# A change to a kernel

A Trainium2 kernel in raw Bass. Each change is traced through the code before it is run; then its result is given, and at the end why.

## The inputs

From the reference program:

~~~python
kernel_name = 'mk_sandwich_d2_jaxref_r4_233af0'
~~~

The reference program's inputs, by name, type and shape:

~~~text
L0_attn_u: float32 [8, 1024, 256]
L0_attn_in_w: float32 [256, 768]
L0_attn_in_b: float32 [768]
L0_attn_short_w: float32 [768, 3]
L0_attn_short_b: float32 [768]
L0_attn_mlp_w1: float32 [3, 64]
L0_attn_mlp_b1: float32 [64]
L0_attn_mlp_w2: float32 [64, 64]
L0_attn_mlp_b2: float32 [64]
L0_attn_mlp_w3: float32 [64, 64]
L0_attn_mlp_b3: float32 [64]
L0_attn_mlp_wo: float32 [64, 256]
L0_attn_freq: float32 [1, 64]
L0_attn_filt_bias: float32 [256]
L0_attn_out_w: float32 [256, 256]
L0_attn_out_b: float32 [256]
L0_ffn_W_r: float32 [256, 256]
L0_ffn_W_k: float32 [256, 256]
L0_ffn_W_v: float32 [256, 256]
L0_ffn_mu_r: float32 [256]
L0_ffn_mu_k: float32 [256]
L1_attn_ln1_g: float32 [256]
L1_attn_ln1_b: float32 [256]
L1_attn_wq: float32 [256, 256]
L1_attn_wk: float32 [256, 256]
L1_attn_wv: float32 [256, 256]
L1_attn_wo: float32 [256, 256]
L1_attn_ln2_g: float32 [256]
L1_attn_ln2_b: float32 [256]
L1_attn_cms_w1: float32 [3, 256, 1024]
L1_attn_cms_b1: float32 [3, 1024]
L1_attn_cms_w2: float32 [3, 1024, 256]
L1_attn_cms_b2: float32 [3, 256]
L1_ffn_gate_w1: float32 [256, 256]
L1_ffn_gate_b1: float32 [256]
L1_ffn_gate_w2: float32 [8, 256]
L1_ffn_gate_b2: float32 [8]
L1_ffn_W1: float32 [1024, 256]
L1_ffn_b1: float32 [1024]
L1_ffn_W2: float32 [256, 1024]
L1_ffn_b2: float32 [256]
L1_ffn_TW1: float32 [8, 1024, 256]
L1_ffn_Tb1: float32 [8, 1024]
L1_ffn_TW2: float32 [8, 256, 1024]
L1_ffn_Tb2: float32 [8, 256]
~~~

## The kernel

This version passes the check below. Parts that the changes do not touch are left out, as marked.

~~~python
from contextlib import ExitStack
import numpy as np
import concourse.bass as bass
from concourse import mybir
P = 128
EPS = 1e-5
F32 = mybir.dt.float32
F32R = mybir.dt.float32r
ALU = mybir.AluOpType
ACT = mybir.ActivationFunctionType
BATCH, SEQ, D = 8, 1024, 256
TOKENS = BATCH * SEQ
DH = D // P
BLK = 512
NBLK = TOKENS // BLK
TT = BLK // P
def wait(eng, sem, value):
    if isinstance(value, int) and value <= 0:
        return
    eng.wait_ge(sem, value)
# ... lines 21 to 29 left out
def after(p, par):
    return (p, 1) if par == 0 else (p + 1, 0)
def before(p, par):
    return (p, 0) if par == 1 else (p - 1, 1)
def three_pass(pe, out, w, x, start, stop):
    (w_hi, w_lo), (x_hi, x_lo) = w, x
    pe.matmul(out, w_lo, x_hi, start=start, stop=False)
    pe.matmul(out, w_hi, x_lo, start=False, stop=False)
    return pe.matmul(out, w_hi, x_hi, start=False, stop=stop)
class Phase:
# ... lines 40 to 46 left out
    def sb(self, name, shape, dt=F32):
        return self.ctx.enter_context(self.nc.sbuf_tensor(f"{self.name}_{name}", shape, dt))
    def ps(self, name, shape, dt=F32):
        return self.ctx.enter_context(self.nc.psum_tensor(f"{self.name}_{name}", shape, dt))
    def sem(self, name):
        self.sems.append(self.nc.alloc_semaphore(name=f"{self.name}_{name}"))
        return self.sems[-1]
# ... lines 54 to 57 left out
        ph = Phase(nc, ctx, name)
# ... lines 59 to 93 left out
class Front:
    def __init__(self, ph, x_dram, ident, in_place=False):
        self.ph, self.x_dram, self.ident = ph, x_dram, ident
        self.x = [ph.sb(f"f_x{b}", [P, TT, D]) for b in range(2)]
        self.xn = self.x if in_place else [ph.sb(f"f_xn{b}", [P, TT, D]) for b in range(2)]
# ... lines 99 to 108 left out
        self.xn_done = ph.sem("f_xn")
        self.turned = ph.sem("f_turned")
    def load(self, sp, p, par):
        i = 2 * p + par
        src = self.x_dram[bass.ds(i * BLK, BLK), :].rearrange("(t p) d -> p t d", p=P)
        sp.dma_start(self.x[par][:, :, :], src).then_inc(self.loaded[par], 16)
    def stats(self, dve, p, par):
# ... lines 116 to 126 left out
    def rstd(self, pool, consts, p, par):
        i = 2 * p + par
        pool.wait_ge(self.mv_done, i + 1)
        wait(pool, self.xn_done, i - 1)
        pool.tensor_tensor(self.ve[par][:, :], self.mv[par][:, :, 1], consts["eps"], ALU.add).then_inc(self.ve_done, 1)
        pool.wait_ge(self.ve_done, i + 1)
        pool.tensor_tensor(self.rs[par][:, :], self.ve[par][:, :], consts["mhalf"], ALU.pow).then_inc(self.rs_done, 1)
    def norm(self, dve, p, par):
        i = 2 * p + par
        dve.wait_ge(self.rs_done, i + 1)
        wait(dve, self.turned, i - 1)
        for t in range(TT):
            last = dve.tensor_scalar(self.xn[par][:, t, :], self.x[par][:, t, :], self.mv[par][:, t, 0:1],
                                     self.rs[par][:, t:t + 1], ALU.subtract, ALU.mult)
        last.then_inc(self.xn_done, 1)
    def turn(self, pe, banks, p, par):
        pe.wait_ge(self.xn_done, 2 * p + par + 1)
        for h in range(DH):
            for t in range(TT):
                last = pe.transpose(banks[h][:, t * P:(t + 1) * P], self.xn[par][:, t, h * P:(h + 1) * P],
                                    self.ident[:, :])
        last.then_inc(self.turned, 1)
class Back:
    def __init__(self, ph, front, y_dram):
        self.ph, self.front, self.y_dram = ph, front, y_dram
# ... lines 152 to 166 left out
    def stats(self, dve, z_sem, z_count, p, par):
# ... lines 168 to 178 left out
    def rstd(self, pool, consts, p, par):
        i = 2 * p + par
        pool.wait_ge(self.mv_done, i + 1)
        wait(pool, self.zn_done, i - 1)
        pool.tensor_tensor(self.ve[par][:, :], self.mv[par][:, :, 1], consts["eps"], ALU.add).then_inc(self.ve_done, 1)
        pool.wait_ge(self.ve_done, i + 1)
        pool.tensor_tensor(self.rs[par][:, :], self.ve[par][:, :], consts["mhalf"], ALU.pow).then_inc(self.rs_done, 1)
    def norm(self, dve, p, par):
# ... lines 187 to 193 left out
    def add(self, pool, p, par):
        pool.wait_ge(self.zn_done, 2 * p + par + 1)
        z = self.z[par]
        pool.tensor_tensor(z[:, :, :], z[:, :, :], self.front.x[par][:, :, :], ALU.add).then_inc(self.added, 1)
    def store(self, eng, p, par):
        i = 2 * p + par
        eng.wait_ge(self.added, i + 1)
        dst = self.y_dram[bass.ds(i * BLK, BLK), :].rearrange("(t p) d -> p t d", p=P)
        eng.dma_start(dst, self.z[par][:, :, :]).then_inc(self.stored[par], 16)
    def all_stored(self, eng):
        for s in self.stored:
            eng.wait_ge(s, 16 * NBLK // 2)
def channel_mix(nc, x_dram, y_dram, consts, W_r, W_k, W_v, mu_r, mu_k):
    with ExitStack() as ctx:
        ph = Phase(nc, ctx, "cm")
        wr = ph.pair("wr", [P, DH, D])
        wk = ph.pair("wk", [P, DH, D])
        wv = ph.pair("wv", [P, DH, D])
# ... lines 212 to 217 left out
        front = Front(ph, x_dram, consts["ident"])
# ... lines 219 to 245 left out
        z_done = ph.sem("z")
# ... lines 247 to 251 left out
            def body(p, par, first, last):
                back.store(sp, p, par)
                if not (isinstance(p, int) and p == NBLK // 2 - 1):
                    front.load(sp, p + 1, par)
# ... lines 256 to 280 left out
        def _(act):
            def take(p, par):
# ... lines 283 to 291 left out
            def body(p, par, first, last):
                i = 2 * p + par
                for n, m in enumerate("kr"):
                    act.wait_ge(mix_done, 2 * i + n + 1)
                    wait(act, r_done if m == "r" else k_done, i - 1)
                    act.activation(mixp[m][par][0][:, :, :], mixed[m][par][:, :, :],
                                   ACT.Identity).then_inc(hi_done, 1)
# ... lines 299 to 304 left out
                wait(act, z_done, i)
# ... lines 306 to 310 left out
                act.activation(kap[0][:, :, :], ka[:, :, :], ACT.Identity).then_inc(kahi_done, 1)
# ... lines 312 to 315 left out
        def _(dve):
            front.stats(dve, 0, 0)
            front.norm(dve, 0, 0)
            def body(p, par, first, last):
# ... lines 320 to 352 left out
                last_.then_inc(z_done, 1)
# ... lines 354 to 357 left out
        def _(pe):
            front.turn(pe, pT, 0, 0)
            def body(p, par, first, last):
# ... lines 361 to 372 left out
                for t in range(TT):
                    for k in range(DH):
                        ts = slice(t * P, (t + 1) * P)
# ... lines 376 to 382 left out
                wait(pe, z_done, i)
                for t in range(TT):
                    for k in range(DH):
                        ts = slice(t * P, (t + 1) * P)
                        mm = three_pass(pe, pV[t // 2][:, t % 2, :], (kap[0][:, k, ts], kap[1][:, k, ts]),
                                        (wv[0][:, k, :], wv[1][:, k, :]), k == 0, k == DH - 1)
                mm.then_inc(v_done, 1)
            rounds(pe, NBLK, body)
def make_consts(nc, ctx, ident_d):
    ph = Phase(nc, ctx, "c")
# ... lines 393 to 405 left out
            pool.memset(mhalf[:, :], -0.5).then_inc(made, 1)
            pool.memset(eps[:, :], EPS).then_inc(made, 1)
            pool.memset(one[:, :], 1.0).then_inc(made, 1)
            pool.wait_ge(made, 3)
    return {"ident": ident, "mhalf": mhalf[:, :], "eps": eps[:, :], "one": one[:, :]}
# ... lines 411 to 424 stand in the diff
        kvd = []
        for h in range(DH):
# ... lines 427 to 453 stand in the diff
        q_mm, k_mm, kv_mm = ph.sem("q_mm"), ph.sem("k_mm"), ph.sem("kv_mm")
        q_ev, k_ev, kv_ev = ph.sem("q_ev"), ph.sem("k_ev"), ph.sem("kv_ev")
        s_mm = ph.sem("s_mm")
        s_ev = ph.sem("s_ev")
        m_mm = ph.sem("m_mm")
        m_ev = ph.sem("m_ev")
        y_mm = ph.sem("y_mm")
        y_ev = ph.sem("y_ev")
        yT_mm = ph.sem("yT_mm")
        yhi_done = ph.sem("yhi")
        ylo_done = ph.sem("ylo")
        o_mm = ph.sem("o_mm")
# ... lines 466 to 484 stand in the diff
        def _(pool):
# ... lines 486 to 492 stand in the diff
                    ins.then_inc(small, 1)
# ... lines 494 to 500 stand in the diff
                step(pool.tensor_tensor(t2, t1, var, ALU.mult))
                step(pool.tensor_tensor(a, t2, consts["eps"], ALU.add))
# ... lines 503 to 516 stand in the diff
                for h in range(DH):
                    last_ = act.activation(hf[:, h, :], pA[h][:, :], ACT.Identity, bias=gb[:, 1, h:h + 1],
                                           scale=gb[:, 0, h:h + 1])
                last_.then_inc(hf_done, 1)
# ... lines 521 to 676 stand in the diff
class Hidden:
    def __init__(self, ph):
        self.g = [ph.sb(f"g{n}", [P, BLK]) for n in range(RING)]
        self.gp = [ph.pair(f"gp{n}", [P, BLK]) for n in range(RING)]
        self.pg = [ph.ps(f"pg{n}", [P, BLK]) for n in range(RING)]
        self.mm = ph.sem("hid_mm")
# ... lines 683 to 686 left out
    def up(self, pe, n, f, w, h, waits):
        s = f % RING
        for sem, value in waits:
            wait(pe, sem, value)
        wait(pe, self.g_done, n - RING + 1)
        for k in range(DH):
            mm = three_pass(pe, self.pg[s][:, :], tuple(x[:, k, f * P:(f + 1) * P] for x in w),
                            tuple(x[:, k, :] for x in h), k == 0, k == DH - 1)
# ... lines 695 to 700 left out
    def high(self, act, n, f):
        s = f % RING
        act.wait_ge(self.g_done, n + 1)
        wait(act, self.used, n - RING + 1)
        act.activation(self.gp[s][0][:, :], self.g[s][:, :], ACT.Identity).then_inc(self.hi_done, 1)
    def low(self, dve, n, f):
        s = f % RING
        dve.wait_ge(self.hi_done, n + 1)
        wait(dve, self.used, n - RING + 1)
        dve.tensor_tensor(self.gp[s][1][:, :], self.g[s][:, :], self.gp[s][0][:, :].bitcast(F32),
                          ALU.subtract).then_inc(self.lo_done, 1)
# ... lines 712 to 719 left out
    def down_tokens(self, pe, n, f, w, banks):
        s = f % RING
        pe.wait_ge(self.lo_done, n + 1)
        for t in range(TT):
            out = banks[t // 2][:, (t % 2) * D:(t % 2 + 1) * D]
            ts = slice(t * P, (t + 1) * P)
# ... lines 726 to 733 left out
def gelu_levels(nc, x_dram, n_dram, y_dram, consts, ln_g, ln_b, w1_d, b1_d, w2_d, b2_d, b2row_d):
    with ExitStack() as ctx:
        ph = Phase(nc, ctx, "gl")
        w1 = [ph.pair(f"w1_{l}", [P, DH, HID]) for l in range(LEVELS)]
        w2 = [ph.pair(f"w2_{l}", [P, FT, D]) for l in range(LEVELS)]
        gb = ph.sb("gb", [P, 2, DH])
# ... lines 740 to 751 left out
        front = Front(ph, n_dram, consts["ident"])
        back = Back(ph, front, y_dram)
        back.front = None
        xres = [ph.sb(f"xres{b}", [P, TT, D]) for b in range(2)]
        hf = [ph.sb(f"hf{b}", [P, DH, BLK]) for b in range(2)]
        hp = [ph.pair(f"hp{b}", [P, DH, BLK]) for b in range(2)]
# ... lines 758 to 762 left out
        hf_done = [ph.sem(f"hf{b}") for b in range(2)]
        hhi_done = [ph.sem(f"hhi{b}") for b in range(2)]
        hlo_done = [ph.sem(f"hlo{b}") for b in range(2)]
        z_done = ph.sem("z")
# ... lines 767 to 801 left out
        def _(pool):
            def finish(p, b):
# ... lines 804 to 806 left out
                pool.tensor_tensor(back.z[b][:, :, :], back.z[b][:, :, :], xres[b][:, :, :],
                                   ALU.add).then_inc(back.added, 1)
            for b in range(2):
                front.rstd(pool, consts, 0, b)
            def body(p, first, last):
                if not first:
                    finish(p - 1, 1)
                for b in range(2):
                    pool.wait_ge(front.loaded[b], 16 * (p + 1))
                    back.z_free(pool, p, b)
                    pool.wait_ge(front.xn_done, 2 * p + b + 1)
                    pool.tensor_tensor(back.z[b][:, :, :], front.x[b][:, :, :],
                                       b2row[:, :].unsqueeze(1).broadcast_to([P, TT, D]), ALU.add).then_inc(moved, 1)
# ... lines 820 to 826 left out
        def _(act):
            def take(p, l, b):
# ... lines 829 to 843 left out
                last_.then_inc(hf_done[b], 1)
            def high(p, l, b):
                n = 3 * p + l
                act.wait_ge(hf_done[b], n + 1)
                wait(act, hid.mm, FT * (2 * (3 * p + l - 1) + b + 1))
                act.activation(hp[b][0][:, :, :], hf[b][:, :, :], ACT.Identity).then_inc(hhi_done[b], 1)
# ... lines 850 to 871 left out
        def _(dve):
            def halves(p, l, b):
                n = 3 * p + l
                dve.wait_ge(hf_done[b], n + 1)
# ... lines 876 to 879 left out
            def out(p, b):
# ... lines 881 to 885 left out
                last_.then_inc(z_done, 1)
# ... lines 887 to 956 left out
EXPERTS = 8
GROUP = P // EXPERTS
GROUPS = 2 * D * HID // (GROUP * HID)
def expert_weights(nc, x_dram, consts, shared, mw_dram, tw_d, base_d, gw1_d, gb1_d, gw2_d, gb2_d, esel_d,
                   delta_d, spread_d, tb1_d, b1_d, tb2_d, b2_d):
    mb1, mb2 = shared
    with ExitStack() as ctx:
        ph = Phase(nc, ctx, "eg")
# ... lines 965 to 982 left out
        with ExitStack() as inner:
# ... lines 984 to 996 left out
                def body(p, par, first, last):
                    if not (isinstance(p, int) and p == NBLK // 2 - 1):
                        sp.wait_ge(front.xn_done, 2 * p + par + 1)
                        front.load(sp, p + 1, par)
# ... lines 1001 to 1005 left out
            def _(act):
                def take(p, par):
                    i = 2 * p + par
                    act.wait_ge(front.turned, i + 1)
                    wait(act, g_mm, i - 1)
                    for h in range(DH):
                        last_ = act.activation(xT[par][:, h, :], pT[h][:, :], ACT.Identity)
                    last_.then_inc(xT_done, 1)
# ... lines 1014 to 1029 left out
                def body(p, par, first, last):
                    i = 2 * p + par
                    if not last:
                        front.stats(dve, *after(p, par))
                        front.norm(dve, *after(p, par))
                    dve.wait_ge(summed, i + 1)
                    dve.tensor_copy(hsum[:, bass.ds(i, 1), :], accs[par][:, :].unsqueeze(1)).then_inc(kept, 1)
# ... lines 1037 to 1052 left out
        with ExitStack() as inner:
# ... lines 1054 to 1058 left out
            ones = gp.sb("ones", [EXPERTS, P])
# ... lines 1060 to 1115 left out
            mm_done, ev_act, ev_dve = gp.sem("mm"), gp.sem("ev_act"), gp.sem("ev_dve")
# ... lines 1117 to 1119 left out
                def body(p, par, first, last):
                    i = 2 * p + par
                    wait(sp, mm_done, i - 1)
                    sp.dma_start(tw[par][:, :], tw_d[bass.ds(i * P, P), :]).then_inc(loaded[par], 16)
                    sp.dma_start(base[par][:, :], base_d[bass.ds(i * GROUP, GROUP), :]).then_inc(loaded[par], 16)
# ... lines 1125 to 1127 left out
                def body(p, par, first, last):
                    i = 2 * p + par
                    pool.wait_ge(ev_act, i + 1)
                    pool.wait_ge(ev_dve, i + 1)
                    dst = mw_dram[:, bass.ds(i * GROUP, GROUP), :]
                    pool.dma_start(dst, mw[par][:, :]).then_inc(stored[par], 16)
# ... lines 1134 to 1138 left out
                def body(p, par, first, last):
                    i = 2 * p + par
                    act.wait_ge(mm_done, i + 1)
                    wait(act, stored[par], 16 * p)
                    act.activation(mw[par][:, 0:BLK], pw[2 * par][:, :], ACT.Identity).then_inc(ev_act, 1)
# ... lines 1144 to 1146 left out
                def body(p, par, first, last):
                    i = 2 * p + par
                    dve.wait_ge(mm_done, i + 1)
                    wait(dve, stored[par], 16 * p)
                    dve.tensor_copy(mw[par][:, BLK:HID], pw[2 * par + 1][:, :]).then_inc(ev_dve, 1)
# ... lines 1152 to 1169 left out
        ph = Phase(nc, ctx, "bm")
        front = Front(ph, x_dram, consts["ident"])
# ... lines 1172 to 1174 left out
        hp = [ph.pair(f"hp{b}", [P, DH, BLK]) for b in range(2)]
# ... lines 1176 to 1186 left out
        hf_done, hhi_done, hlo_done = ph.sem("hf"), ph.sem("hhi"), ph.sem("hlo")
        z_done = ph.sem("z")
# ... lines 1189 to 1372 left out
FILT = 64
# ... lines 1374 to 1376 left out
KT = HALF // P
# ... lines 1378 to 1387 left out
        ph = Phase(nc, ctx, "lf")
# ... lines 1389 to 1392 left out
        wo = ph.sb("wo", [FILT, D])
# ... lines 1394 to 1407 left out
        t1 = ph.sb("t1", [P, KT, 5, D])
# ... lines 1409 to 1500 left out
def hyena(nc, x_dram, y_dram, consts, cos_d, sin_d, filter_args, in_w, in_b, sw_d, sb_d, out_w, outb_d):
    with ExitStack() as ctx:
        ph = Phase(nc, ctx, "hy")
# ... lines 1504 to 1510 left out
        wo = ph.pair("wo", [P, DH, D])
# ... lines 1512 to 1519 left out
        front = Front(ph, x_dram, consts["ident"], in_place=True)
        xres = ph.sb("xres", [P, 2 * TT, D])
        hp = [ph.pair(f"hp{b}", [P, DH, BLK]) for b in range(2)]
# ... lines 1523 to 1527 left out
        both = ph.pair("both", [P, 2 * SEQ])
        vT = [x[:, :].rearrange("p (k r c) -> p k r c", k=KT, r=2) for x in both]
        yp = [x[:, :].rearrange("p (h t) -> p h t", h=DH) for x in both]
# ... lines 1531 to 1556 left out
        z_done, st_done, mv_done, ve_done, rs_done = (ph.sem(x) for x in ("z", "st", "mv", "ve", "rs"))
# ... lines 1558 to 1585 left out
        def _(pool):
            front.rstd(pool, consts, 0, 0)
            front.rstd(pool, consts, 0, 1)
            def body(i, first, last):
# ... lines 1590 to 1609 left out
                pool.tensor_tensor(z, z, xres[:, :, :], ALU.add).then_inc(added, 1)
            batches(pool, body)
        @block.scalar
        def _(act):
            def high(i, b):
                act.wait_ge(front.turned, 2 * i + b + 1)
                wait(act, in_mm, 12 * i)
                for h in range(DH):
                    last_ = act.activation(hp[b][0][:, h, :], pF[h][:, :], ACT.Identity)
                last_.then_inc(hhi, 1)
            def project(i):
                for n, (m, _, _) in enumerate(ORDER):
# ... lines 1622 to 1632 left out
                    act.activation(acc[:, :], u[:, 2:SEQ + 2], ACT.Identity, bias=sbias[:, m:m + 1],
                                   scale=sw[:, 2, m:m + 1]).then_inc(t0_done, 1)
            def vt_high(i):
                for q in range(KT):
# ... lines 1637 to 1639 left out
                    act.activation(vT[0][:, q, :, :], pG[q][:, :].rearrange("p (r c) -> p r c", r=2),
                                   ACT.Identity).then_inc(vT_hi, 1)
# ... lines 1642 to 1646 left out
            def body(i, first, last):
                for k in range(KT):
                    act.wait_ge(half, 16 * i + 4 * (k + 1))
                    wait(act, i_mm, 4 * i + k - 1)
                    act.activation(yk[k % 2][0][:, :, :], yf[:, :, :], ACT.Identity).then_inc(y_hi, 1)
# ... lines 1652 to 1654 left out
                act.activation(yp[0], zy[:, :].rearrange("p (h t) -> p h t", h=DH), ACT.Identity).then_inc(yv_hi, 1)
# ... lines 1656 to 1661 left out
        def _(dve):
            def low(i, b):
                dve.wait_ge(hhi, 2 * i + b + 1)
                wait(dve, in_mm, 12 * i)
                for h in range(DH):
                    last_ = dve.tensor_tensor(hp[b][1][:, h, :], pF[h][:, :], hp[b][0][:, h, :].bitcast(F32),
                                              ALU.subtract)
                last_.then_inc(hlo, 1)
            def short_conv(i):
                for n, (m, kind, h) in enumerate(ORDER):
# ... lines 1672 to 1674 left out
                    dve.scalar_tensor_tensor(acc[:, :], u[:, 1:SEQ + 1], sw[:, 1, m:m + 1], acc[:, :],
                                             ALU.mult, ALU.add).then_inc(cv, 1)
                    dve.wait_ge(cv, base + 1)
                    dst = {"x1": x1[:, :], "v": acc[:, :], "x0": x0[:, h, :]}[kind]
                    dve.scalar_tensor_tensor(dst, u[:, 0:SEQ], sw[:, 0, m:m + 1], acc[:, :],
                                             ALU.mult, ALU.add).then_inc(cv, 1)
# ... lines 1681 to 1688 left out
            def y_low(i, k):
                dve.wait_ge(y_hi, 4 * i + k + 1)
                dve.tensor_tensor(yk[k % 2][1][:, :, :], yf[:, :, :], yk[k % 2][0][:, :, :].bitcast(F32),
                                  ALU.subtract).then_inc(y_lo, 1)
            def products(i, k):
                re, im = (pF[2 * (k % 2) + x][:, :].rearrange("p (r c) -> p r c", r=2) for x in range(2))
                def combine(o):
# ... lines 1696 to 1698 left out
                    dve.tensor_tensor(m[:, 0, :, :], m[:, 0, :, :], m[:, 1, :, :],
                                      ALU.subtract if o % 2 == 0 else ALU.add).then_inc(comb, 1)
# ... lines 1701 to 1723 left out
            def body(i, first, last):
# ... lines 1725 to 1754 left out
                last_.then_inc(z_done, 1)
                dve.wait_ge(z_done, i + 1)
# ... lines 1757 to 1774 left out
        def _(pe):
# ... lines 1776 to 1797 left out
            def forward(i, k):
                if k == 0:
                    pe.wait_ge(vT_lo, 4 * (i + 1))
                    wait(pe, z_done, i)
# ... lines 1802 to 1820 left out
            def project_out(i, last):
# ... lines 1822 to 1834 left out
            def body(i, first, last):
# ... lines 1836 to 1842 left out
                project_out(i, last)
# ... lines 1844 to 1846 left out
def program(nc, t, out):
# ... lines 1848 to 1852 left out
    with ExitStack() as ctx:
        consts = make_consts(nc, ctx, t["identity"])
        hyena(nc, t["u"], xs[0], consts, t["cos"], t["sin"],
              tuple(t[n] for n in ("pos", "times", "decay", "mlp_w1", "mlp_w2", "mlp_w3", "mlp_wo", "mlp_b", "freq",
                                   "filt_bias", "half_angle")),
# ... lines 1858 to 1864 stand in the diff
        shared = ph.sb("mb1", [P, BATCH, FT]), ph.sb("mb2", [P, BATCH, D])
        expert_weights(nc, xs[2], consts, shared, mw, t["expert_rows"], t["base_rows"], t["gate_w1"], t["gate_b1"],
                       t["gate_w2"], t["gate_b2"], t["expert_select"], t["row_select"], t["row_spread"],
                       t["Tb1"], t["b1"], t["Tb2"], t["b2"])
        batch_mlp(nc, xs[2], out, consts, shared, mw)
def tables():
    f = np.float32
# ... lines 1872 to 1875 left out
    time = np.linspace(0.0, 1.0, SEQ).astype(f)
    angle = (f(1e-4) * (f(TWO_PI) * np.linspace(0.0, SEQ - 1.0, SEQ).astype(f) / f(SEQ))).astype(f)
    deltas = np.linspace(np.log(0.01) / 1.5, np.log(0.01) / 0.3, D).astype(f)
    k = np.arange(HALF) + 0.5
    grid = TWO_PI / SEQ * np.outer(k, k)
    half = np.pi * k / SEQ
    head = np.arange(P) // HD
    got = {
        "identity": np.eye(P), "cos": rows(np.cos(grid)), "sin": rows(np.sin(grid)),
# ... lines 1885 to 1891 stand in the diff
    return {n: np.ascontiguousarray(a, dtype=f) for n, a in got.items()}
def kernel(**inputs):
    import concourse.bacc as bacc
    from concourse.bass_utils import run_bass_kernel_spmd
    def columns(v):
# ... lines 1897 to 1899 left out
    def part(prefix):
        return lambda name: np.asarray(inputs[f"{prefix}_{name}"])
# ... lines 1902 to 1904 left out
    experts = np.concatenate([g("TW1").transpose(0, 2, 1), w2_rows], 1)
    given = {
        "u": a("u").reshape(TOKENS, D), "in_w": rows(a("in_w")), "in_b": columns(a("in_b")),
        "short_w": np.concatenate([columns(sw[:, j]) for j in range(3)], 1), "short_b": columns(a("short_b")),
        "mlp_w1": a("mlp_w1"), "mlp_w2": a("mlp_w2"), "mlp_w3": a("mlp_w3"), "mlp_wo": a("mlp_wo"),
        "mlp_b": np.stack([a("mlp_b1"), a("mlp_b2"), a("mlp_b3")], 1), "freq": a("freq").T,
# ... lines 1911 to 1913 left out
        "wq": rows(l("wq")), "wk": rows(l("wk")), "wv": rows(l("wv")), "wo": rows(l("wo")),
        "ln1_g": columns(l("ln1_g")), "ln1_b": columns(l("ln1_b")),
        "ln2_g": columns(l("ln2_g")), "ln2_b": columns(l("ln2_b")),
        "cms_w1": np.stack([rows(w) for w in l("cms_w1")]), "cms_w2": np.stack([rows(w) for w in l("cms_w2")]),
# ... lines 1918 to 1926 left out
    for name, value in {**given, **tables()}.items():
# ... lines 1928 to 1933 left out
~~~

## The check

Each version is built for the chip and then run in the instruction-level simulator with its race detector on. The run must end, and the outputs must be finite and agree with the reference within bounds. A version can fail by a data race, a semaphore race, a deadlock, NaN or inf, wrong values, a read of memory that it has not written, or a refusal by the build. The simulator fills memory that was never written with NaN and refuses most reads of bytes that still belong to an earlier tile. The race detector takes semaphore waits and drains, with what follows from them, as order. Queue order serves between TensorE's matmuls and transposes, except in the row-tile case below; on another engine it does not order a compute instruction's write after an earlier compute instruction's read, whatever the distance. It also counts as data races, when nothing orders them, two engines on one PSUM bank and 32-partition quadrant, reads included; two matmuls from different row tiles of one tiling mode into one bank and quadrant; and two Pool instructions in which different Q7 cores both read or both write the same 16 partitions, the cores being counted from each operand's start partition. A wait on an engine's compute instruction covers its earlier compute instructions. Most reads of SBUF or PSUM bytes last written under another tensor's name are refused, padding included.

## Change 1, to the kernel above

~~~diff
--- before.py
+++ after.py
@@ -411,14 +411,14 @@
 HEADS = 16
 HD = D // HEADS
 CHUNK = 128
-PAIRS = P // (2 * HD)
-def linear_attention(nc, x_dram, y_dram, consts, wq, wk, wv, wo, ln_g, ln_b, odd_d, causal_d, same_d):
+QUAD = 4
+def linear_attention(nc, x_dram, y_dram, consts, wq, wk, wv, wo, ln_g, ln_b, quarter_d, causal_d, same_d):
     with ExitStack() as ctx:
         ph = Phase(nc, ctx, "la")
         w = {n: ph.pair(f"w{n}", [P, DH, D]) for n in ("q", "k", "o")}
         wkv = ph.pair("wkv", [P, DH, 2 * D])
         gb = ph.sb("gb", [P, 2, DH])
-        odd = ph.sb("odd", [P, 2])
+        quarter = ph.sb("quarter", [P, QUAD])
         causal = ph.sb("causal", [P, P])
         same = ph.sb("same", [P, DH, P])
         flat = lambda t: tuple(x[:, :, :].rearrange("p a b -> p (a b)") for x in t)
@@ -427,27 +427,29 @@
             for n, src in enumerate((wk, wv)):
                 kvd.append((tuple(t[:, h, n * D:(n + 1) * D] for t in wkv), src[:, h * D:(h + 1) * D]))
         load_weights(nc, "lal",
-                     [(gb[:, 0, :], ln_g), (gb[:, 1, :], ln_b), (odd[:, :], odd_d), (causal[:, :], causal_d),
+                     [(gb[:, 0, :], ln_g), (gb[:, 1, :], ln_b), (quarter[:, :], quarter_d), (causal[:, :], causal_d),
                       (same[:, 0, :], same_d), (same[:, 1, :], same_d)],
                      [(flat(w["q"]), wq), (flat(w["k"]), wk), (flat(w["o"]), wo)] + kvd)
         front = Front(ph, x_dram, consts["ident"])
-        tmp = ph.sb("tmp", [P, 5, TT])
+        tmp = [ph.sb(f"tmp{b}", [P, 5, TT]) for b in range(2)]
         res = [ph.sb(f"res{b}", [P, TT]) for b in range(2)]
+        n_res = [ph.sb(f"n_res{b}", [P, TT, D]) for b in range(2)]
         hf = ph.sb("hf", [P, DH, BLK])
         hp = ph.pair("hp", [P, DH, BLK])
-        qT = ph.sb("qT", [P, DH, BLK])
-        kE = [ph.sb(f"kE{o}", [P, DH, BLK]) for o in range(2)]
-        kv = ph.sb("kv", [P, TT, 2 * D])
-        sT = [ph.sb(f"sT{b}", [P, PAIRS, 4, P]) for b in range(2)]
+        qT = [ph.sb(f"qT{b}", [P, DH, BLK]) for b in range(2)]
+        kE = [[ph.sb(f"kE{b}{o}", [P, DH, BLK]) for o in range(QUAD)] for b in range(2)]
+        kv = [ph.sb(f"kv{b}", [P, TT, 2 * D]) for b in range(2)]
+        sT = [ph.sb(f"sT{b}", [P, 4, QUAD, P]) for b in range(2)]
         state = [ph.sb(f"state{b}", [P, DH, P]) for b in range(2)]
         ys = ph.sb("ys", [P, TT, D])
         yp = ph.pair("yp", [P, DH, BLK])
         z = [ph.sb(f"z{b}", [P, TT, D]) for b in range(2)]
-        pA = [ph.ps(f"pA{h}", [P, BLK]) for h in range(DH)]
-        pS = [ph.ps(f"pS{j}", [P, 4, P]) for j in range(PAIRS)]
+        pA = [ph.ps(f"pA{h}", [P, BLK]) for h in range(2)]
+        pS = [ph.ps(f"pS{j}", [P, QUAD, P]) for j in range(4)]
         pY = ph.ps("pY", [P, 2 * D])
         pM = ph.ps("pM", [P, DH * P * 2])
         small = ph.sem("small")
+        n_done = ph.sem("n_res")
         hf_done = ph.sem("hf")
         hhi_done = ph.sem("hhi")
         hlo_done = ph.sem("hlo")
@@ -466,19 +468,27 @@
         z_done = ph.sem("z")
         stored = [ph.sem(f"stored{b}") for b in range(2)]
         block = ctx.enter_context(nc.Block())
+        STATES = 2 * TT - 1
+        END = NBLK // 2
+        def states(p, par, t):
+            return STATES * p + TT * par + t
         @block.sync
         def _(sp):
             front.load(sp, 0, 0)
             front.load(sp, 0, 1)
-            def body(p, par, first, last):
-                i = 2 * p + par
-                if not (isinstance(p, int) and p == NBLK // 2 - 1):
-                    sp.wait_ge(front.xn_done, i + 1)
-                    front.load(sp, p + 1, par)
+            def store(p, par):
+                i = 2 * p + par
                 sp.wait_ge(z_done, i + 1)
                 dst = y_dram[bass.ds(i * BLK, BLK), :].rearrange("(t p) d -> p t d", p=P)
                 sp.dma_start(dst, z[par][:, :, :]).then_inc(stored[par], 16)
+            def body(p, par, first, last):
+                if not (isinstance(p, int) and p == END - 1):
+                    sp.wait_ge(front.xn_done, 2 * p + par + 1)
+                    front.load(sp, p + 1, par)
+                if not first:
+                    store(*before(p, par))
             rounds(sp, NBLK, body)
+            store(END - 1, 1)
             for s in stored:
                 sp.wait_ge(s, 16 * NBLK // 2)
         @block.gpsimd
@@ -486,7 +496,7 @@
             def rstd(p, par):
                 i = 2 * p + par
                 var = front.mv[par][:, :, 1]
-                a, r1, r2, t1, t2 = (tmp[:, n, :] for n in range(5))
+                a, r1, r2, t1, t2 = (tmp[par][:, n, :] for n in range(5))
                 count = [0]
                 def step(ins):
                     count[0] += 1
@@ -494,7 +504,7 @@
                     pool.wait_ge(small, 7 * i + count[0])
                 pool.wait_ge(front.mv_done, i + 1)
                 wait(pool, front.xn_done, i - 1)
-                wait(pool, z_done, i - 1)
+                wait(pool, n_done, i - 1)
                 step(pool.tensor_tensor(a, var, consts["eps"], ALU.add))
                 step(pool.tensor_tensor(r1, a, consts["mhalf"], ALU.pow))
                 step(pool.tensor_tensor(t1, r1, r1, ALU.mult))
@@ -503,14 +513,24 @@
                 step(pool.tensor_tensor(r2, a, consts["mhalf"], ALU.pow))
                 step(pool.tensor_tensor(res[par][:, :], a, r2, ALU.mult))
                 pool.tensor_tensor(front.rs[par][:, :], r1, r2, ALU.mult).then_inc(front.rs_done, 1)
+            def keep(p, par):
+                i = 2 * p + par
+                pool.wait_ge(front.xn_done, i + 1)
+                wait(pool, z_done, i - 1)
+                pool.tensor_tensor(n_res[par][:, :, :], front.xn[par][:, :, :],
+                                   res[par][:, :].unsqueeze(2).broadcast_to([P, TT, D]), ALU.mult).then_inc(n_done, 1)
             rstd(0, 0)
+            rstd(0, 1)
+            keep(0, 0)
             def body(p, par, first, last):
                 if not last:
-                    rstd(*after(p, par))
+                    keep(*after(p, par))
+                if not (isinstance(p, int) and p == END - 1):
+                    rstd(p + 1, par)
             rounds(pool, NBLK, body)
         @block.scalar
         def _(act):
-            def body(p, par, first, last):
+            def take(p, par):
                 i = 2 * p + par
                 act.wait_ge(front.turned, i + 1)
                 wait(act, hlo_done, i)
@@ -521,156 +541,272 @@
                 act.wait_ge(hf_done, i + 1)
                 wait(act, kv_mm, TT * i)
                 act.activation(hp[0][:, :, :], hf[:, :, :], ACT.Identity).then_inc(hhi_done, 1)
+            def queries(p, par):
+                i = 2 * p + par
                 act.wait_ge(q_mm, i + 1)
-                wait(act, y_mm, TT * i)
+                wait(act, y_mm, TT * (i - 1))
                 for h in range(DH):
-                    last_ = act.activation(qT[:, h, :], pA[h][:, :], ACT.Identity)
+                    last_ = act.activation(qT[par][:, h, :], pA[h][:, :], ACT.Identity)
                 last_.then_inc(q_ev, 1)
+            def keys(p, par):
+                i = 2 * p + par
                 act.wait_ge(k_mm, i + 1)
-                wait(act, s_mm, TT * i)
-                for o in range(2):
-                    for h in range(DH):
-                        last_ = act.activation(kE[o][:, h, :], pA[h][:, :], ACT.Identity, scale=odd[:, o:o + 1])
+                wait(act, s_mm, 4 * TT * (i - 1))
+                for h in range(DH):
+                    for o in range(QUAD):
+                        last_ = act.activation(kE[par][o][:, h, :], pA[h][:, :], ACT.Identity,
+                                               scale=quarter[:, o:o + 1])
                 last_.then_inc(k_ev, 1)
-                for t in range(TT):
-                    act.wait_ge(y_mm, TT * i + t + 1)
-                    if t == 0:
-                        wait(act, yT_mm, i)
-                    act.activation(ys[:, t, :], pY[:, 0:D], ACT.Identity).then_inc(y_ev, 1)
+            def output(p, par, t):
+                i = 2 * p + par
+                act.wait_ge(y_mm, TT * i + t + 1)
+                if t == 0:
+                    wait(act, yT_mm, i)
+                act.activation(ys[:, t, :], pY[:, 0:D], ACT.Identity).then_inc(y_ev, 1)
+            def high(p, par):
+                i = 2 * p + par
                 act.wait_ge(yT_mm, i + 1)
                 wait(act, o_mm, i)
                 for h in range(DH):
                     last_ = act.activation(yp[0][:, h, :], pA[h][:, :], ACT.Identity)
                 last_.then_inc(yhi_done, 1)
+            take(0, 0)
+            queries(0, 0)
+            keys(0, 0)
+            def body(p, par, first, last):
+                if not last:
+                    take(*after(p, par))
+                if not first:
+                    output(*before(p, par), TT - 1)
+                    high(*before(p, par))
+                output(p, par, 0)
+                if not last:
+                    queries(*after(p, par))
+                output(p, par, 1)
+                if not last:
+                    keys(*after(p, par))
+                output(p, par, 2)
             rounds(act, NBLK, body)
+            output(END - 1, 1, TT - 1)
+            high(END - 1, 1)
         @block.vector
         def _(dve):
-            front.stats(dve, 0, 0)
-            front.norm(dve, 0, 0)
-            def body(p, par, first, last):
-                i = 2 * p + par
-                if not last:
-                    front.stats(dve, *after(p, par))
+            def low(p, par):
+                i = 2 * p + par
                 dve.wait_ge(hf_done, i + 1)
                 dve.wait_ge(hhi_done, i + 1)
                 wait(dve, kv_mm, TT * i)
                 dve.tensor_tensor(hp[1][:, :, :], hf[:, :, :], hp[0][:, :, :].bitcast(F32),
                                   ALU.subtract).then_inc(hlo_done, 1)
-                for t in range(TT):
-                    dve.wait_ge(kv_mm, TT * i + t + 1)
-                    if t == 0:
-                        wait(dve, y_mm, TT * i)
-                    dve.tensor_copy(kv[:, t, :], pS[t][:, :, :].rearrange("p a b -> p (a b)")).then_inc(kv_ev, 1)
-                if not last:
-                    front.norm(dve, *after(p, par))
-                for t in range(TT):
-                    c = TT * i + t
-                    wait(dve, y_mm, c - 1)
-                    for j in range(PAIRS):
-                        dve.wait_ge(s_mm, c + 1)
-                        mask = causal[:, :].unsqueeze(1).broadcast_to([P, 4, P])
-                        dve.tensor_tensor(sT[t % 2][:, j, :, :], pS[j][:, :, :], mask, ALU.mult).then_inc(s_ev, 1)
-                    if not (par == 1 and t == TT - 1):
-                        dve.wait_ge(m_mm, 7 * p + TT * par + t + 1)
-                        dve.tensor_tensor(state[t % 2][:, :, :],
-                                          pM[:, 0:DH * P].rearrange("p (a b) -> p a b", a=DH),
-                                          same[:, :, :], ALU.mult).then_inc(m_ev, 1)
+            def keep_kv(p, par, t):
+                i = 2 * p + par
+                dve.wait_ge(kv_mm, TT * i + t + 1)
+                if t == 0:
+                    wait(dve, y_mm, TT * (i - 1))
+                dve.tensor_copy(kv[par][:, t, :], pA[t % 2][:, :]).then_inc(kv_ev, 1)
+            def scores(p, par, t):
+                c = TT * (2 * p + par) + t
+                wait(dve, y_mm, c - 1)
+                for j in range(4):
+                    dve.wait_ge(s_mm, 4 * c + j + 1)
+                    mask = causal[:, :].unsqueeze(1).broadcast_to([P, QUAD, P])
+                    dve.tensor_tensor(sT[t % 2][:, j, :, :], pS[j][:, :, :], mask, ALU.mult).then_inc(s_ev, 1)
+            def keep_state(p, par, t):
+                if par == 1 and t == TT - 1:
+                    return
+                dve.wait_ge(m_mm, states(p, par, t) + 1)
+                dve.tensor_tensor(state[t % 2][:, :, :],
+                                  pM[:, 0:DH * P].rearrange("p (a b) -> p a b", a=DH),
+                                  same[:, :, :], ALU.mult).then_inc(m_ev, 1)
+            def y_low(p, par):
+                i = 2 * p + par
                 dve.wait_ge(yhi_done, i + 1)
                 wait(dve, o_mm, i)
                 for h in range(DH):
                     last_ = dve.tensor_tensor(yp[1][:, h, :], pA[h][:, :], yp[0][:, h, :].bitcast(F32), ALU.subtract)
                 last_.then_inc(ylo_done, 1)
+            def total(p, par):
+                i = 2 * p + par
                 dve.wait_ge(o_mm, i + 1)
+                dve.wait_ge(n_done, i + 1)
                 wait(dve, stored[par], 16 * p)
-                for t in range(TT):
-                    po = pS[t // 2][:, 2 * (t % 2):2 * (t % 2) + 2, :].rearrange("p a b -> p (a b)")
-                    last_ = dve.scalar_tensor_tensor(z[par][:, t, :], front.xn[par][:, t, :], res[par][:, t:t + 1],
-                                                     po, ALU.mult, ALU.add)
+                for h in range(2):
+                    last_ = dve.tensor_tensor(z[par][:, 2 * h:2 * h + 2, :],
+                                              pA[h][:, :].rearrange("p (t d) -> p t d", t=2),
+                                              n_res[par][:, 2 * h:2 * h + 2, :], ALU.add)
                 last_.then_inc(z_done, 1)
+            for b in range(2):
+                front.stats(dve, 0, b)
+                front.norm(dve, 0, b)
+            low(0, 0)
+            for t in range(TT):
+                keep_kv(0, 0, t)
+            def body(p, par, first, last):
+                ahead = not (isinstance(p, int) and p == END - 1)
+                scores(p, par, 0)
+                keep_state(p, par, 0)
+                if ahead:
+                    front.stats(dve, p + 1, par)
+                if not last:
+                    low(*after(p, par))
+                scores(p, par, 1)
+                if not first:
+                    y_low(*before(p, par))
+                keep_state(p, par, 1)
+                scores(p, par, 2)
+                if not first:
+                    total(*before(p, par))
+                keep_state(p, par, 2)
+                if ahead:
+                    front.norm(dve, p + 1, par)
+                scores(p, par, 3)
+                if not last:
+                    keep_kv(*after(p, par), 0)
+                    keep_kv(*after(p, par), 1)
+                keep_state(p, par, 3)
+                if not last:
+                    keep_kv(*after(p, par), 2)
+                    keep_kv(*after(p, par), 3)
             rounds(dve, NBLK, body)
+            y_low(END - 1, 1)
+            total(END - 1, 1)
         @block.tensor
         def _(pe):
-            def body(p, par, first, last):
-                i = 2 * p + par
-                wait(pe, ylo_done, i)
+            def turn(p, par):
+                wait(pe, kv_ev, TT * (2 * p + par))
                 front.turn(pe, pA, p, par)
+            def feature_major(p, par, name, done, emptied):
+                i = 2 * p + par
+                for sem, value in emptied:
+                    wait(pe, sem, value)
                 pe.wait_ge(hf_done, i + 1)
                 pe.wait_ge(hlo_done, i + 1)
-                hh, hl = hp
-                for name, done, free in (("q", q_mm, None), ("k", k_mm, q_ev)):
-                    if free is not None:
-                        pe.wait_ge(free, i + 1)
-                    for m in range(DH):
-                        for k in range(DH):
-                            wh, wl = (x[:, k, m * P:(m + 1) * P] for x in w[name])
-                            mm = three_pass(pe, pA[m][:, :], (wh, wl), (hh[:, k, :], hl[:, k, :]),
-                                            k == 0, k == DH - 1)
-                    mm.then_inc(done, 1)
-                wait(pe, z_done, i)
-                for t in range(TT):
-                    ts = slice(t * P, (t + 1) * P)
+                for m in range(DH):
                     for k in range(DH):
-                        mm = three_pass(pe, pS[t][:, :, :].rearrange("p a b -> p (a b)"),
-                                        (hh[:, k, ts], hl[:, k, ts]),
-                                        (wkv[0][:, k, :], wkv[1][:, k, :]), k == 0, k == DH - 1)
-                    mm.then_inc(kv_mm, 1)
-                pe.wait_ge(k_ev, i + 1)
-                pe.wait_ge(kv_ev, TT * (i + 1))
-                for t in range(TT):
-                    c = TT * i + t
-                    ts = slice(t * P, (t + 1) * P)
-                    if t:
-                        pe.wait_ge(s_ev, PAIRS * c)
+                        mm = three_pass(pe, pA[m][:, :], tuple(x[:, k, m * P:(m + 1) * P] for x in w[name]),
+                                        tuple(x[:, k, :] for x in hp), k == 0, k == DH - 1)
+                mm.then_inc(done, 1)
+            def token_major(p, par, t):
+                i = 2 * p + par
+                if t < 2:
+                    pe.wait_ge(k_ev, i + 1)
+                else:
+                    pe.wait_ge(kv_ev, TT * i + t - 1)
+                ts = slice(t * P, (t + 1) * P)
+                for k in range(DH):
+                    mm = three_pass(pe, pA[t % 2][:, :], tuple(x[:, k, ts] for x in hp),
+                                    tuple(x[:, k, :] for x in wkv), k == 0, k == DH - 1)
+                mm.then_inc(kv_mm, 1)
+            def scores(p, par, t):
+                i = 2 * p + par
+                c = TT * i + t
+                ts = slice(t * P, (t + 1) * P)
+                if t == 0:
+                    pe.wait_ge(q_ev, i + 1)
+                    pe.wait_ge(k_ev, i + 1)
+                for h in range(DH):
+                    for g in range(2):
+                        j = 2 * h + g
+                        js = slice(64 * g, 64 * (g + 1))
+                        wait(pe, s_ev, 4 * (c - 1) + j + 1)
+                        for o in range(QUAD):
+                            mm = pe.matmul(pS[j][:, o, :], kE[par][o][js, h, ts], qT[par][js, h, ts],
+                                           start=True, stop=True)
+                        mm.then_inc(s_mm, 1)
+            def add_state(p, par, t):
+                if par == 1 and t == TT - 1:
+                    return
+                wait(pe, m_ev, states(p, par, t))
+                if t == 0:
+                    pe.wait_ge(kv_ev, TT * (2 * p + par + 1))
+                for h in range(DH):
+                    hs = slice(h * P, (h + 1) * P)
+                    mm = pe.matmul(pM[:, hs], kv[par][:, t, hs], kv[par][:, t, D + h * P:D + (h + 1) * P],
+                                   start=(par == 0 and t == 0 and h == 0), stop=True, skip_group_check=True)
+                mm.then_inc(m_mm, 1)
+            def output(p, par, t):
+                c = TT * (2 * p + par) + t
+                ts = slice(t * P, (t + 1) * P)
+                wait(pe, y_ev, c)
+                begun = False
+                if not (par == 0 and t == 0):
+                    pe.wait_ge(m_ev, states(p, par, t))
                     for h in range(DH):
-                        for o in range(2):
-                            for j in range(PAIRS):
-                                js = slice(2 * HD * j, 2 * HD * (j + 1))
-                                mm = pe.matmul(pS[j][:, 2 * h + o, :], kE[o][js, h, ts], qT[js, h, ts],
-                                               start=True, stop=True)
-                    mm.then_inc(s_mm, 1)
-                    if not (par == 1 and t == TT - 1):
-                        n = 7 * p + TT * par + t
-                        wait(pe, m_ev, n)
-                        for h in range(DH):
-                            hs = slice(h * P, (h + 1) * P)
-                            mm = pe.matmul(pM[:, hs], kv[:, t, hs], kv[:, t, D + h * P:D + (h + 1) * P],
-                                           start=(par == 0 and t == 0 and h == 0), stop=True,
-                                           skip_group_check=True)
-                        mm.then_inc(m_mm, 1)
-                    wait(pe, y_ev, c)
-                    begun = False
-                    if not (par == 0 and t == 0):
-                        pe.wait_ge(m_ev, 7 * p + TT * par + t)
-                        for h in range(DH):
-                            pe.matmul(pY[:, h * P:(h + 1) * P], qT[:, h, ts], state[(t - 1) % 2][:, h, :],
-                                      start=not begun, stop=False, skip_group_check=True)
-                            begun = True
-                    for h in range(DH):
-                        for j in range(PAIRS):
-                            pe.wait_ge(s_ev, PAIRS * c + j + 1)
-                            for o in range(2):
-                                head = 8 * h + 2 * j + o
-                                vs = slice(head * HD, (head + 1) * HD)
-                                mm = pe.matmul(pY[:, vs], sT[t % 2][:, j, 2 * h + o, :],
-                                               kv[:, t, D + head * HD:D + (head + 1) * HD],
-                                               start=not begun, stop=True, skip_group_check=True)
-                                begun = True
-                    mm.then_inc(y_mm, 1)
+                        pe.matmul(pY[:, h * P:(h + 1) * P], qT[par][:, h, ts], state[(t - 1) % 2][:, h, :],
+                                  start=not begun, stop=False, skip_group_check=True)
+                        begun = True
+                for j in range(4):
+                    pe.wait_ge(s_ev, 4 * c + j + 1)
+                    for o in range(QUAD):
+                        head = QUAD * j + o
+                        vs = slice(head * HD, (head + 1) * HD)
+                        mm = pe.matmul(pY[:, vs], sT[t % 2][:, j, o, :],
+                                       kv[par][:, t, D + head * HD:D + (head + 1) * HD],
+                                       start=not begun, stop=True, skip_group_check=True)
+                        begun = True
+                mm.then_inc(y_mm, 1)
+            def turn_y(p, par):
+                i = 2 * p + par
+                wait(pe, hf_done, min(i + 3, NBLK) if isinstance(i, int) else i + 3)
                 pe.wait_ge(y_ev, TT * (i + 1))
                 for h in range(DH):
                     for t in range(TT):
                         mm = pe.transpose(pA[h][:, t * P:(t + 1) * P], ys[:, t, h * P:(h + 1) * P],
                                           consts["ident"][:, :])
                 mm.then_inc(yT_mm, 1)
+            def project_out(p, par):
+                i = 2 * p + par
                 pe.wait_ge(ylo_done, i + 1)
+                wait(pe, q_ev, min(i + 3, NBLK) if isinstance(i, int) else i + 3)
                 for t in range(TT):
-                    po = pS[t // 2][:, 2 * (t % 2):2 * (t % 2) + 2, :].rearrange("p a b -> p (a b)")
+                    po = pA[t // 2][:, (t % 2) * D:(t % 2 + 1) * D]
                     ts = slice(t * P, (t + 1) * P)
                     for k in range(DH):
-                        mm = three_pass(pe, po, (yp[0][:, k, ts], yp[1][:, k, ts]),
-                                        (w["o"][0][:, k, :], w["o"][1][:, k, :]), k == 0, k == DH - 1)
+                        mm = three_pass(pe, po, tuple(x[:, k, ts] for x in yp),
+                                        tuple(x[:, k, :] for x in w["o"]), k == 0, k == DH - 1)
                 mm.then_inc(o_mm, 1)
+            turn(0, 0)
+            feature_major(0, 0, "q", q_mm, [])
+            feature_major(0, 0, "k", k_mm, [(q_ev, 1)])
+            for t in range(TT):
+                token_major(0, 0, t)
+            def body(p, par, first, last):
+                i = 2 * p + par
+                nxt = after(p, par)
+                prv = None if first else before(p, par)
+                scores(p, par, 0)
+                if not last:
+                    turn(*nxt)
+                if prv:
+                    output(*prv, TT - 1)
+                add_state(p, par, 0)
+                scores(p, par, 1)
+                if prv:
+                    turn_y(*prv)
+                output(p, par, 0)
+                add_state(p, par, 1)
+                if not last:
+                    feature_major(*nxt, "q", q_mm, [(ylo_done, i)])
+                scores(p, par, 2)
+                if prv:
+                    project_out(*prv)
+                output(p, par, 1)
+                add_state(p, par, 2)
+                if not last:
+                    feature_major(*nxt, "k", k_mm, [(z_done, i), (q_ev, i + 2)])
+                scores(p, par, 3)
+                if not last:
+                    token_major(*nxt, 0)
+                    token_major(*nxt, 1)
+                output(p, par, 2)
+                add_state(p, par, 3)
+                if not last:
+                    token_major(*nxt, 2)
+                    token_major(*nxt, 3)
             rounds(pe, NBLK, body)
+            output(END - 1, 1, TT - 1)
+            turn_y(END - 1, 1)
+            project_out(END - 1, 1)
 HID = 1024
 FT = HID // P
 RING = 4
@@ -1858,7 +1994,7 @@
               t["in_w"], t["in_b"], t["short_w"], t["short_b"], t["out_w"], t["out_b"])
         channel_mix(nc, xs[0], xs[1], consts, t["W_r"], t["W_k"], t["W_v"], t["mu_r"], t["mu_k"])
         linear_attention(nc, xs[1], mid, consts, t["wq"], t["wk"], t["wv"], t["wo"], t["ln1_g"], t["ln1_b"],
-                         t["head_parity"], t["causal"], t["same_head"])
+                         t["head_of_four"], t["causal"], t["same_head"])
         gelu_levels(nc, xs[1], mid, xs[2], consts, t["ln2_g"], t["ln2_b"], t["cms_w1"], t["cms_b1"], t["cms_w2"],
                     t["cms_b2"], t["cms_b2_last"])
         ph = Phase(nc, ctx, "shared")
@@ -1885,7 +2021,7 @@
         "pos": np.stack([time, np.cos(angle), -np.sin(angle)]),
         "times": time.reshape(KT, P, 2).transpose(1, 0, 2).reshape(P, 2 * KT), "decay": -np.abs(deltas),
         "half_angle": np.concatenate([columns(g / HALF) for g in (np.cos(half), np.sin(half), -np.sin(half))], 1),
-        "head_parity": np.stack([head % 2 == 0, head % 2 == 1], 1), "causal": np.triu(np.ones((P, P))),
+        "head_of_four": np.stack([head % QUAD == o for o in range(QUAD)], 1), "causal": np.triu(np.ones((P, P))),
         "same_head": head[:, None] == head[None, :], "expert_select": np.repeat(np.eye(EXPERTS), GROUP, 1),
         "row_select": np.tile(np.eye(GROUP), (EXPERTS, 1)), "row_spread": np.tile(np.eye(GROUP), (1, BATCH)),
     }
~~~

### Trace

1. Hunks in order.
- `PAIRS` becomes `QUAD = 4`; `odd` [P,2] becomes `quarter` [P,4].
- `tmp`, `qT`, `kv` and `kE` get a buffer per parity; `n_res` and `n_done` are new; `pA`, `pS`, `pY`, `pM` keep 2+4+1+1 banks.
- SP: `store` is delayed by one block.
- Pool: `rstd` runs two blocks ahead, and `keep` is new.
- ACT, DVE, PE: bodies become a software pipeline, with kv and output projection moved from `pS` to `pA`.
- Table `head_parity` becomes `head_of_four`.

2. Head mapping. Bank j=2h+g holds rows `js = slice(64*g, 64*(g+1))`, which are heads 8h+4g..+3. `kE[par][o]` keeps rows with head%4==o, so slot (j,o) is head 8h+4g+o. `head = QUAD * j + o` gives the same, and `sT[t%2][:, j, o, :]` has the same index. For j=3, o=2 both give 14. `quarter` is loaded from a [128,4] table, cast to float by `got`'s return. Values agree.

3. Do two row tiles now share a bank? `pS[j]` with j=2h+g fixes g, so banks 0 and 2 see rows 0-63 only, and banks 1 and 3 see rows 64-127 only. All other matmuls use 128 rows in other banks. `s_mm` is raised four times per chunk, alternately by the two row tiles; the Trainium skill's TensorE page says matmuls start and complete in program order, so count 4c+j+1 means bank j. DVE waits for exactly `4 * c + j + 1`, and PE reuses the bank after `s_ev >= 4*(c-1)+j+1`. Closed.

4. Bank `pA`, steady body b (next b+1, previous b-1), PE order: turn, turn_y, q, project_out, k, token_major.
- turn(b+1) waits `kv_ev >= 4(b+1)`: all kv copies of b are out.
- turn_y(b-1) waits `hf_done >= i+3` = b+2: hf of b+1 is out.
- q(b+1) waits `(ylo_done, i)` = b: y_low(b-1), itself after `yhi_done`.
- project_out(b-1) waits `q_ev >= b+2`.
- k(b+1) waits `z_done >= b` and `q_ev >= b+2`.
- token_major t=0,1 waits `k_ev >= b+2`; t=2 waits kv_ev 4(b+1)+1, t=3 one more; each matches bank t%2.
Each overwrite has the count of the last reader.

5. Ends of that chain. At b=0 there is no previous block: q(1) follows turn(1) through `hf_done >= 2`. At b=15 turn is skipped, so turn_y(14) follows token_major(15,3); `add_state(15,0)` before it waits `kv_ev >= 64`. After the rounds, turn_y(15) overwrites project_out(14) with no `z_done` wait: can total(14) still be reading `pA`? Before it, output(15,3) waits `s_ev >= 256`, raised by DVE's scores(15,3). In DVE's body 15, `total(*before(p, par))` stands before `scores(p, par, 3)`, and a wait on an engine's compute instruction covers its earlier compute instructions. Ordered. `min(i + 3, NBLK)` caps ints at 16; a loop register p of at most 6 gives at most 15.

6. `state`, `pM`, `pY`. keep_state(t) overwrites `state[t%2]`, read last by output(t-1). PE issues output(t-1) before add_state(t), and keep_state waits that add_state's `m_mm`. For t=0 the reader is output(prev,3), also before add_state(0). Count 7p+4par+t skips (1,3) on both engines. output(t) waits `m_ev >= states(p,par,t)`, so state t-1 is written. `pM` starts only at par 0, t 0, h 0, clearing the bank's bits; h=1 then overwrites. `pY` waits `y_ev >= c`. Closed.

7. Double buffers. Queries(i) waits `y_mm >= 4(i-1)`, all outputs of i-2. Keys(i) waits `s_mm >= 16(i-1)`, all scores of i-2. keep_kv(i,0) waits `y_mm >= 4(i-1)`; add_state of i-2 precedes its last output. `sT[t%2]` waits `y_mm >= c-1`, so output c-2 is done. `hp` halves wait `kv_mm >= 4i`, later than the q and k passes on PE. Single `ys` waits `yT_mm >= i`; `yp` waits `o_mm >= i`. All counts hold.

8. Front and Pool. Norm(b+2) overwrites `xn[par]`, which keep(b) reads on Pool. Norm waits `rs_done >= b+3`, and rstd(b+2) had waited `n_done >= i-1` = b+1, so keep(b) ended. `turned >= b+1` covers PE. `n_res[par]` for i waits `z_done >= i-1`, so total(i-2) has read it; total waits `n_done >= i+1`. `res[par]` is read by keep(i), and rstd(i+2) waits n_done i+1. `tmp[par]` is last read by the `rs` product; rstd(i+2)'s wait for norm(i) covers it. Seven steps match `7 * i + count[0]`.

Is `mv[par]` overwritten by stats(b+2) while norm(b) reads it on the same engine? Low(b) in body b-1 waits `hf_done >= b+1`, which follows turn(b) and so norm(b)'s `xn_done`. Closed whatever the left-out stats lines add.

9. Deadlock, body b. ACT's take(b+1) needs turn(b+1), low(b) and V3(b), all from earlier positions. DVE's low(b+1) needs take; scores(1) needs S1 and `y_mm >= 4b`, which is output(b-1,3), before S1. y_low(b-1) needs high(b-1), after turn_y(b-1), whose `hf_done` needs only take. Q(b+1) then gets ylo. Queries(b+1) follows output(b,0) and feeds project_out. total(b-1) needs scores(2), `y_mm >= 4b+1`, project_out and keep(b-1). K then gets z_done; keys follow output(b,1), which PE issues before K. V2 needs kv0, after norm(b+2) and scores(3), whose `y_mm >= 4b+2` is output(b,1). norm needs rstd(b+2), after keep(b+1), which needs only `z_done >= b`, earlier on DVE. SP loads b+2 before waiting for z of b-1. A DAG throughout.

Prologue: norm(0,1) needs rs 2; Pool runs both rstds before keep(0,0). The tail runs output, turn_y, high, y_low, project_out, total, store in matching order.

10. Legality and space. Pool touches only SBUF (`xn`, `res`, `n_res`). DVE's total has one PSUM operand. 64-row operands start at partitions 0 and 64. project_out puts two sequential groups in a bank, each finished before the next clears bits. Large buffers total about 152 KiB against about 208. `z` reuse waits `stored >= 16p`; the last SP waits are 128 each.

11. `rounds` is left out; the printed END test takes the last p as an int, as the former loader did. The riskiest access is turn_y(15) over total(14)'s read of `pA`, closed by `pe.wait_ge(s_ev, 4 * c + j + 1)` in output(15,3). No fault was found; the forecast is a pass.

Verdict before the run: it passes the check (chance of passing: 88 in 100).

### Result

The version passed the check.

## Why change 1 passed

A near version failed with a data race:

~~~text
PsumBankConflict: PSUM bank conflict (core 0): PE WRITE(la_pA0) and the earlier Activation READ(la_pA0) both use PSUM bank 0, partitions 0-31, and nothing orders them: the earlier instruction is Activation instruction #463 and engine PE is only synchronized with Activation instructions through #461.
Prior Instruction I-7330 : ACT Activation wait:S[la_y_mm]>=4 out=[dt.float32@la_qT0_set:[[1024, 128], [1, 512]]] in=[dt.float32@la_pA0_set:[[512, 128], [1, 512]], 0, 1, 0] func=ActivationFunctionType.Identity 
[cut]
~~~

From that version to this one:

~~~diff
--- before.py
+++ after.py
@@ -748,5 +748,5 @@
             def turn_y(p, par):
                 i = 2 * p + par
-                wait(pe, hf_done, i + 2 if not (isinstance(p, int) and i == NBLK - 1) else NBLK)
+                wait(pe, hf_done, min(i + 3, NBLK) if isinstance(i, int) else i + 3)
                 pe.wait_ge(y_ev, TT * (i + 1))
                 for h in range(DH):
@@ -758,5 +758,5 @@
                 i = 2 * p + par
                 pe.wait_ge(ylo_done, i + 1)
-                wait(pe, q_ev, i + 2 if not (isinstance(p, int) and i == NBLK - 1) else NBLK)
+                wait(pe, q_ev, min(i + 3, NBLK) if isinstance(i, int) else i + 3)
                 for t in range(TT):
                     po = pA[t // 2][:, (t % 2) * D:(t % 2 + 1) * D]
~~~

The weakest point is the reuse of `pA`, which now carries turn, turn_y, q, project_out, k and kv. In body b, `feature_major(*nxt, "q", ...)` fills `pA` for block b+1 and `project_out(*prv)` then overwrites it. ACT must have run `queries` of b+1 in between. With i = b-1, `wait(pe, q_ev, min(i + 3, NBLK) ...)` asks for b+2 increments, which include that read.

The near version asked for `i + 2` = b+1, one block short. Its message names an ACT read of `la_pA0` into `la_qT0` with `wait:S[la_y_mm]>=4`. Since `queries` waits `TT * (i - 1)`, that is block 2. The PE instruction is not printed; it is likely project_out(0) in body 1. PE knew ACT only through #461. That fits `ylo_done`, which covers high(0); output(1,0) and the first `queries` copy follow.

The rule is from the message and the check: PE and ACT on one PSUM bank and quadrant need an order. The PSUM page reports the same collision on trn2.

The `turn_y` edit looks redundant in the steady bodies: `y_ev >= TT * (i + 1)` is raised by an ACT output issued after `take` of b+1 (not run separately).

The trace in hindsight. The forecast was right. Step 4 decided it: "project_out(b-1) waits `q_ev >= b+2`" is the count that the near version lacked.

Step 9 is false in "keep(b+1), which needs only `z_done >= b`": `keep` also has `pool.wait_ge(front.xn_done, i + 1)`, here b+2. That norm belongs to an earlier body, so the absence of a cycle stands.

Step 5's tail counts, 64 and 256, hold on recount, as does step 10's sum of about 152 KiB. Step 11 ranked turn_y(15) as riskiest; the near run points to project_out instead.

Steps 5 and 11 rested on the left-out `rounds` for the range and type of p, and the result settles that doubt for the check.

To carry over. When a software pipeline lets several stages share PSUM banks, check for each overwrite that the wait counts the read of the block actually held in the bank, which here runs two blocks ahead of the one being projected.
